# A change to a kernel

A Trainium2 kernel in Tile for eight cores. Each change is traced through the code before it is run; then its result is given, and at the end why.

## The inputs

From the reference program:

~~~python
kernel_name = 'mk_hybrid_d1_jaxref_r8_ac2b22'
~~~

The reference program's inputs, by name, type and shape, before any split over the cores:

~~~text
L0_attn_a_x: bfloat16 [4, 512, 128]
L0_attn_a_norm_weight: bfloat16 [128]
L0_attn_a_w_qkv: bfloat16 [384, 128]
L0_attn_a_temperature: bfloat16 [8, 1, 1]
L0_attn_a_w_out: bfloat16 [128, 128]
L0_attn_b_W_qkv: bfloat16 [128, 384]
L0_attn_b_b_qkv: bfloat16 [384]
L0_attn_b_W_proj: bfloat16 [128, 128]
L0_attn_b_b_proj: bfloat16 [128]
L0_ffn_router_w: bfloat16 [8, 128]
L0_ffn_actor_w1: bfloat16 [50, 128]
L0_ffn_actor_b1: bfloat16 [50]
L0_ffn_actor_w2: bfloat16 [6, 50]
L0_ffn_actor_b2: bfloat16 [6]
L0_ffn_gate_w: bfloat16 [8, 336, 128]
L0_ffn_up_w: bfloat16 [8, 336, 128]
L0_ffn_down_w: bfloat16 [8, 128, 336]
~~~

## The kernel

This version passes the check below. Parts that the changes do not touch are left out, as marked.

~~~python
import math
from concourse import bass, mybir
from concourse.masks import make_identity
from concourse.replica_groups import *
from concourse.libnrt import *
dt = mybir.dt
A = mybir.AluOpType
F = mybir.ActivationFunctionType
AX = mybir.AxisListType
BF, H16, F32 = dt.bfloat16, dt.float16, dt.float32
GRP = [list(range(8))]
NEG = -1e30
SC = 8 ** -0.5
T1, T2, T3, T4 = -math.log(9.0), -math.log(3.0), math.log(0.85 / 0.15), math.log(19.0)
GS = 2.0 ** -9
def input_shard_spec():
    c8 = ("core_a", "core_b", "hbm")
    return {
        "L0_attn_a_x": (("core_a", "core_b"), None, None),
        "L0_ffn_gate_w": (c8, None, None),
        "L0_ffn_up_w": (c8, None, None),
        "L0_ffn_down_w": (c8, None, None),
    }
def popc(m):
    return bin(m).count("1")
WARM = {}
class Filled:
    def __init__(self, eng):
        self.eng, self.n, self.src = eng, 0, None
    def ahead(self):
        for _ in range(WARM.get(self.n, 0) if self.src else 0):
            ps, a = self.src
            self.eng.matmul(ps[:], lhsT=a[:], rhs=a[:], start=True, stop=True)
        self.n += 1
    def matmul(self, *a, **k):
        self.ahead()
        return self.eng.matmul(*a, **k)
    def transpose(self, *a, **k):
        self.ahead()
        return self.eng.transpose(*a, **k)
def kernel(tc, ins, outs):
    nc = tc.nc
    V, S, P, T = nc.vector, nc.scalar, nc.gpsimd, Filled(nc.tensor)
    xin = ins["L0_attn_a_x"]
    out = outs[0]
    ET = mybir.EngineType
    with tc.sbuf_pool(name="c", bufs=1) as c, tc.sbuf_pool(name="w", bufs=2) as w, \
            tc.psum_pool(name="pt", bufs=3) as pt, tc.psum_pool(name="pg", bufs=2) as pg, \
            tc.psum_pool(name="pu", bufs=2) as pu, \
            tc.psum_pool(name="pw", bufs=1) as pw, \
            tc.manual_schedule(engines={ET.PE, ET.Activation, ET.DVE, ET.Pool}):
        def sb(shape, d, name):
            return c.tile(shape, d, name=name)
# ... lines 54 to 71 left out
        tp = ins["L0_attn_a_temperature"].rearrange("h a b -> h (a b)")
        L = nc.sync.dma_start
# ... lines 74 to 99 left out
        wps = pw.tile([128, 128], F32, name="wps")
        T.src = (wps, onesb)
        eps11 = sb([128, 1], F32, "eps11")
        V.memset(eps11[:], 1e-11)
        eps5 = sb([128, 1], F32, "eps5")
# ... lines 105 to 108 left out
        V.memset(zrow[:], 0.0)
        mhalf = sb([128, 2], F32, "mhalf")
        V.memset(mhalf[:], -0.5)
        w1p = sb([64, 128], BF, "w1p")
        V.memset(w1p[:], 0.0)
# ... lines 114 to 119 left out
        V.memset(pick[:, 50:51], 1.0 / 16)
        w2f = sb([128, 16], F32, "w2f")
        V.memset(w2f[:], 0.0)
        make_identity(nc, idh[:])
        mask = sb([128, 8, 16], F32, "mask")
        P.memset(mask[:], 0.0)
        P.affine_select(out=mask[:], in_=mask[:], compare_op=A.is_ge, fill=NEG, base=0,
                        pattern=[[-16, 8], [0, 16]], channel_multiplier=1)
        P.affine_select(out=mask[:], in_=mask[:], compare_op=A.is_ge, fill=NEG, base=15,
                        pattern=[[16, 8], [0, 16]], channel_multiplier=-1)
        idf = sb([128, 128], F32, "idf")
        P.tensor_copy(out=idf[:], in_=idb[:])
        tri = sb([128, 2, 8, 8], F32, "tri")
        P.memset(tri[:], 0.0)
        for e in range(1, 8):
            P.memset(tri[:, :, e, 0:e], 1.0)
        myg = sb([128, 336], BF, "myg")
        myu = sb([128, 336], BF, "myu")
        myd = sb([112, 3, 128], BF, "myd")
        psg = pt.tile([128, 336], BF, name="tp")
        for t in range(3):
            T.transpose(psg[:, t * 112:(t + 1) * 112], gw[:, t, :], idb[:112, :112])
        S.copy(out=myg[:], in_=psg[:])
        psu = pt.tile([128, 336], BF, name="tp")
        for t in range(3):
            T.transpose(psu[:, t * 112:(t + 1) * 112], uw[:, t, :], idb[:112, :112])
        psd = pg.tile([112, 3, 128], BF, name="g")
# ... lines 147 to 149 left out
        psw = pu.tile([128, 3, 128], BF, name="u")
# ... lines 151 to 160 left out
        V.tensor_copy(out=myu[:], in_=psu[:])
        lnv = sb([128, 4], F32, "lnv")
        S.activation(out=lnv[:], in_=mv[:, :, 1], func=F.Ln, scale=1.0 + 1e-6, bias=eps11[:])
        S.activation(out=rs[:], in_=lnv[:], func=F.Exp, scale=-0.5)
        S.copy(out=myd[:], in_=psd[:])
        for t in range(4):
# ... lines 167 to 169 left out
        P.tensor_copy(out=nw[:], in_=nwb[:])
        etmp = sb([128, 1], F32, "etmp")
        P.tensor_scalar(out=etmp[:], in0=tpb[:], scalar1=math.log(1.0 / GS), scalar2=None, op0=A.add)
        allg = sb([128, 8, 336], BF, "allg")
        allu = sb([128, 8, 336], BF, "allu")
        alld = sb([112, 8, 384], BF, "alld")
        with tc.collective(replica_groups=GRP, shared_outs=[allg[:], allu[:], alld[:]], sems=3) as cc:
            i1 = cc.remote_dma_broadcast_einops(allg[:], myg[:], remote_sem=cc.sems[0], repeat="R p f -> S p R f")
            P.tensor_copy(out=w1p[0:50, :], in_=w1[:])
            b1f = sb([128, 1], F32, "b1f")
# ... lines 180 to 188 left out
            cc.wait_inc(cc.sems[1], i2, acquire=[allu[:]])
            cc.wait_inc(cc.sems[2], i3, acquire=[alld[:]])
        idm = sb([128, 3, 128], BF, "idm")
        for i, cf in enumerate((2.0, 7.0, 5.0)):
# ... lines 193 to 198 left out
        S.activation(out=wT[:], in_=psw[:], func=F.Copy, scale=nw[:])
        G = pg.tile([128, 128], F32, name="g")
# ... lines 201 to 203 left out
        V.tensor_copy(out=zo[:], in_=z[:, bass.ds(hv * 2, 2), :])
        Gs = sb([128, 128], H16, "Gs")
        V.tensor_scalar(out=Gs[:], in0=G[:], scalar1=GS, scalar2=None, op0=A.mult)
        xo = sb([128, 2, 128], BF, "xo")
        V.tensor_copy(out=xo[:], in_=x4[:, bass.ds(hv * 2, 2), :])
        pso = pt.tile([128, 128], BF, name="tp")
        T.transpose(pso[:], wo[:], idb[:])
        pszo = pt.tile([128, 256], H16, name="tp")
        for j in range(2):
            T.transpose(pszo[:, j * 128:(j + 1) * 128], zo[:, j, :], idh[:])
        GW = pu.tile([128, 256], F32, name="u")
        T.matmul(GW[:], lhsT=Gs[:], rhs=wqkT, start=True, stop=True)
        zoT = sb([128, 256], H16, "zoT")
        S.copy(out=zoT[:], in_=pszo[:])
        prod = sb([128, 256], H16, "prod")
        V.tensor_tensor(out=prod[:], in0=GW[:], in1=wqkT, op=A.mult)
        gwk = sb([128, 128], H16, "gwk")
        S.copy(out=gwk[:], in_=GW[:, 128:256])
        NR = pg.tile([128, 130], F32, name="g")
        T.matmul(NR[:, 0:128], lhsT=onesh[:], rhs=prod[:, 128:256], start=True, stop=True)
        T.matmul(NR[:, 128:129], lhsT=prod[:, 0:128], rhs=onesh[:, 0:1], start=True, stop=True)
        SS = pu.tile([128, 128], F32, name="u")
        T.matmul(SS[:], lhsT=wT[:, 0, :], rhs=gwk[:], start=True, stop=True)
        nrm = sb([128, 130], F32, "nrm")
        V.tensor_scalar(out=nrm[:, 0:129], in0=NR[:, 0:129], scalar1=1e-24 * GS, scalar2=None, op0=A.max)
        psv = pt.tile([128, 256], F32, name="tp")
        T.matmul(psv[:], lhsT=wT[:, 2, :], rhs=zoT[:], start=True, stop=True)
        S.activation(out=nrm[:, 0:129], in_=nrm[:, 0:129], func=F.Ln, scale=1.0 / GS)
        rk = sb([128, 128], F32, "rk")
        rq = sb([128, 1], F32, "rq")
        S.activation(out=rk[:], in_=nrm[:, 0:128], func=F.Exp, scale=-0.5)
        S.activation(out=rq[:], in_=nrm[:, 128:129], func=F.Exp, scale=-0.5, bias=etmp[:])
        woT = sb([128, 128], H16, "woT")
        S.copy(out=woT[:], in_=pso[:])
        lg = sb([128, 128], F32, "lg")
        V.tensor_tensor(out=lg[:], in0=SS[:], in1=rk[:], op=A.mult)
        mx = sb([128, 1], F32, "mx")
        V.tensor_tensor_reduce(out=lg[:], in0=lg[:], in1=mask[:].rearrange("p a b -> p (a b)"), scale=1.0,
                               scalar=-3e38, op0=A.add, op1=A.max, accum_out=mx[:])
        nmx = sb([128, 1], F32, "nmx")
        V.tensor_scalar(out=nmx[:], in0=mx[:], scalar1=rq[:], scalar2=-1.0, op0=A.mult, op1=A.mult)
        at = sb([128, 128], F32, "at")
        sm = sb([128, 1], F32, "sm")
        vT = sb([128, 256], H16, "vT")
        S.copy(out=vT[:], in_=psv[:])
        S.activation(out=at[:], in_=lg[:], func=F.Exp, bias=nmx[:], scale=rq[:], accum_out=sm[:])
        psr = pt.tile([128, 72], BF, name="tp")
        T.transpose(psr[:, 0:64], w1p[:], idb[:64, :64])
        T.transpose(psr[:, 64:72], rw[:], idb[:8, :8])
        rwT = sb([128, 72], BF, "rwT")
        V.tensor_copy(out=rwT[:], in_=psr[:])
        V.reciprocal(out=sm[:], in_=sm[:])
        ath = sb([128, 128], H16, "ath")
        V.tensor_scalar(out=ath[:], in0=at[:], scalar1=sm[:], scalar2=None, op0=A.mult)
        ps2 = pt.tile([128, 8], F32, name="tp")
        for o in (0, 64):
            T.matmul(ps2[o:o + 64, :], lhsT=w2n[:], rhs=idf[0:8, 0:8], start=True, stop=False)
            T.matmul(ps2[o:o + 64, :], lhsT=pick[:], rhs=b2c[:], start=False, stop=True)
        V.tensor_copy(out=w2f[0:64, 0:8], in_=ps2[0:64, :])
        V.tensor_copy(out=w2f[64:128, 8:16], in_=ps2[64:128, :])
        Bp = pg.tile([128, 128], F32, name="g")
        T.matmul(Bp[:], lhsT=ath[:], rhs=woT[:], start=True, stop=True)
        Bh = sb([128, 128], H16, "Bh")
        V.tensor_copy(out=Bh[:], in_=Bp[:])
        x1 = [sb([128, 128], F32, f"x1_{j}") for j in range(2)]
        Y = [pu.tile([128, 128], F32, name="u") for _ in range(2)]
        for j in range(2):
            T.matmul(Y[j][:], lhsT=vT[:, j * 128:(j + 1) * 128], rhs=Bh[:], start=True, stop=True)
        def ln_rstd(x, n, j):
            m = sb([128, 2], F32, f"mv{n}{j}")
            st = sb([128, 6], F32, f"bst{n}{j}")
            v = sb([128, 1], F32, f"ve{n}{j}")
            r = sb([128, 1], F32, f"r{n}{j}")
            V.bn_stats(out=st[:], in_=x[:])
            V.bn_aggr(out=m[:], in_=st[:])
            V.tensor_scalar(out=v[:], in0=m[:, 1:2], scalar1=1e-5, scalar2=None, op0=A.add)
            P.tensor_tensor(out=r[:], in0=v[:], in1=mhalf[:, 0:1], op=A.pow)
            return m, r
        def norm(out, x, mr):
            V.tensor_scalar(out=out[:], in0=x[:], scalar1=mr[0][:, 0:1], scalar2=mr[1][:], op0=A.subtract, op1=A.mult)
        BL = [(e, t) for e in range(8) for t in range(3)]
        class FFN:
            def __init__(f, n):
                f.n = n
                f.zf, f.zT, f.zL, f.psz = [None] * 2, [None] * 2, [None] * 2, [None] * 2
                f.s = [[None] * 6, [None] * 6]
                f.h = [[None] * 6, [None] * 6]
                f.y = [[None] * 3, [None] * 3]
                f.pr = [[None] * 3, [None] * 3]
                f.O = [None] * 2
            def znorm(f, x, mr, j):
                n = f.n
                f.zf[j] = sb([128, 128], F32, f"zf{n}{j}")
                norm(f.zf[j], x, mr)
                f.psz[j] = pt.tile([128, 128], F32, name="tp")
                T.transpose(f.psz[j][:], f.zf[j][:], idf[:])
            def zevac(f, j, eng):
                f.zT[j] = sb([128, 128], H16, f"zT{f.n}{j}")
                (V.tensor_copy if eng is V else S.copy)(out=f.zT[j][:], in_=f.psz[j][:])
            def zlow(f, j):
                f.zL[j] = sb([128, 128], H16, f"zL{f.n}{j}")
                V.tensor_tensor(out=f.zL[j][:], in0=f.psz[j][:], in1=f.zT[j][:], op=A.subtract)
            def gate(f, j, q):
                g = pg.tile([128, 4, 128], F32, name="g")
                for i, (e, t) in enumerate(BL[4 * q:4 * q + 4]):
                    T.matmul(g[0:112, i, :], lhsT=allg[:, e, t * 112:(t + 1) * 112], rhs=f.zT[j][:], start=True, stop=True)
                f.s[j][q] = w.tile([112, 4, 128], H16, name=f"s{q % 4}")
                S.activation(out=f.s[j][q][:], in_=g[0:112], func=F.Silu)
            def router(f):
                R = pt.tile([128, 144], F32, name="tp")
                f.R = R
                for j in range(2):
                    for src, a, b in ((f.zT[j], True, False), (f.zL[j], False, True)):
                        T.matmul(R[j * 64:(j + 1) * 64, 16:144], lhsT=rwT[:, 0:64], rhs=src[:], start=a, stop=b)
                for j in range(2):
                    for src, a, b in ((f.zT[j], True, False), (f.zL[j], False, True)):
                        T.matmul(R[:, j * 8:(j + 1) * 8], lhsT=src[:], rhs=rwT[:, 64:72], start=a, stop=b)
            def router2(f):
                R = f.R
                a1 = w.tile([128, 128], F32, name="a1")
                V.tensor_scalar(out=a1[:], in0=R[:, 16:144], scalar1=b1f[:], scalar2=None, op0=A.add)
                lgt = w.tile([128, 2, 8], F32, name="lgt")
                V.tensor_copy(out=lgt[:], in_=R[:, 0:16].rearrange("p (a b) -> p a b", a=2))
                a2 = w.tile([128, 128], F32, name="a2")
                V.tensor_tensor(out=a2[:], in0=a1[:], in1=a1[:], op=A.mult)
                lm = w.tile([128, 2], F32, name="lm")
                V.reduce_max(out=lm[:], in_=lgt[:], axis=AX.X)
                V.scalar_tensor_tensor(out=a2[:], in0=a2[:], scalar=1.0 / 0.044715, in1=a1[:], op0=A.add, op1=A.mult)
                dd = w.tile([128, 2, 8], F32, name="dd")
                V.tensor_tensor(out=dd[:], in0=lgt[:], in1=lm[:].unsqueeze(2).to_broadcast([128, 2, 8]), op=A.subtract)
                th = w.tile([128, 128], F32, name="th")
                S.activation(out=th[:], in_=a2[:], func=F.Tanh, scale=0.044715 * math.sqrt(2.0 / math.pi))
                S.activation(out=dd[:], in_=dd[:], func=F.Tanh, scale=0.5)
                cmp = w.tile([128, 2, 8, 2, 8], F32, name="cmp")
                other = lgt[:].unsqueeze(2).to_broadcast([128, 2, 8, 8])
                mine = lgt[:].unsqueeze(3).to_broadcast([128, 2, 8, 8])
                V.tensor_tensor(out=cmp[:, :, :, 1, :], in0=other, in1=mine, op=A.is_equal)
                P.tensor_tensor(out=cmp[:, :, :, 1, :], in0=cmp[:, :, :, 1, :], in1=tri[:], op=A.mult)
                f.ge = w.tile([128, 128], F32, name="ge")
                V.scalar_tensor_tensor(out=f.ge[:], in0=th[:], scalar=1.0, in1=a1[:], op0=A.add, op1=A.mult)
                f.rank = w.tile([128, 2, 8], F32, name="rank")
                f.ex = w.tile([128, 2, 8], F32, name="ex")
                f.dd, f.cmp, f.other, f.mine = dd, cmp, other, mine
            def router3(f):
                dd, ex = f.dd, f.ex
                den = w.tile([128, 2, 8], F32, name="den")
                es = w.tile([128, 2], F32, name="es")
                kl = w.tile([128, 2, 8], F32, name="kl")
                km = w.tile([128, 2, 8], F32, name="km")
                ki = w.tile([128, 2, 8], dt.uint32, name="ki")
                kf = w.tile([128, 2], F32, name="kf")
                f.sc = sb([128, 2, 8], F32, f"sc{f.n}")
                KL = pt.tile([128, 2, 8], F32, name="tp")
                T.matmul(KL[:].rearrange("p j k -> p (j k)"), lhsT=f.ge[:], rhs=w2f[:], start=True, stop=True)
                V.tensor_scalar(out=den[:], in0=dd[:], scalar1=-1.0, scalar2=1.0, op0=A.mult, op1=A.add)
                V.tensor_tensor(out=f.cmp[:, :, :, 0, :], in0=f.other, in1=f.mine, op=A.is_gt)
                V.reciprocal(out=den[:], in_=den[:])
                V.scalar_tensor_tensor(out=ex[:], in0=dd[:], scalar=1.0, in1=den[:], op0=A.add, op1=A.mult)
                f.st = (kl, km, ki, kf, es, KL)
            def router4(f):
                ex = f.ex
                kl, km, ki, kf, es, KL = f.st
                V.tensor_scalar(out=kl[:], in0=KL[:], scalar1=30.0, scalar2=-30.0, op0=A.min, op1=A.max)
                V.reduce_sum(out=es[:], in_=ex[:], axis=AX.X)
                for j in range(2):
                    V.max(out=km[:, j, :], in_=kl[:, j, :])
                V.reciprocal(out=es[:], in_=es[:])
                for j in range(2):
                    V.max_index(out=ki[:, j, :], in_max=km[:, j, :], in_values=kl[:, j, :])
                V.tensor_tensor(out=ex[:], in0=ex[:], in1=es[:].unsqueeze(2).to_broadcast([128, 2, 8]), op=A.mult)
                V.tensor_copy(out=kf[:], in_=ki[:, :, 0])
                V.reduce_sum(out=f.rank[:], in_=f.cmp[:].rearrange("p a e c f -> p a e (c f)"), axis=AX.X)
                for j in range(2):
                    V.scalar_tensor_tensor(out=f.sc[:, j, :], in0=f.rank[:, j, :], scalar=kf[:, j:j + 1], in1=ex[:, j, :],
                                           op0=A.is_le, op1=A.mult)
            def up(f, j, q, evac=False):
                u = pu.tile([128, 4, 128], F32, name="u")
                for i, (e, t) in enumerate(BL[4 * q:4 * q + 4]):
                    T.matmul(u[0:112, i, :], lhsT=allu[:, e, t * 112:(t + 1) * 112], rhs=f.zT[j][:], start=True, stop=True)
                h = w.tile([112, 4, 128], H16, name=f"h{q % 2}")
                if evac:
                    uc = w.tile([112, 4, 128], H16, name="uc")
                    S.copy(out=uc[:], in_=u[0:112])
                    V.tensor_tensor(out=h[:], in0=f.s[j][q][:], in1=uc[:], op=A.mult)
                else:
                    V.tensor_tensor(out=h[:], in0=f.s[j][q][:], in1=u[0:112], op=A.mult)
                f.h[j][q] = h
            GR = ((0, 4), (4, 7), (7, 8))
            def down(f, j, q):
                for i, (e, t) in enumerate(BL[4 * q:4 * q + 4]):
                    k = next(i for i, (a, b) in enumerate(f.GR) if a <= e < b)
                    if t == 0 and e == f.GR[k][0]:
                        if k == 2:
                            f.O[j] = pt.tile([128, 128], F32, name="tp")
                        f.y[j][k] = pt.tile([128, f.GR[k][1] - e, 128], F32, name="tp")
                    T.matmul(f.y[j][k][:, e - f.GR[k][0], :], lhsT=f.h[j][q][:, i, :], rhs=alld[:, e, t * 128:(t + 1) * 128],
                             start=(t == 0), stop=(t == 2))
            def weigh(f, j, k):
                a, b = f.GR[k]
                n = b - a
                f.pr[j][k] = w.tile([128, n, 128], H16, name=f"pr{k}")
                V.tensor_tensor(out=f.pr[j][k][:], in0=f.y[j][k][:], in1=f.sc[:, j, a:b].unsqueeze(2).to_broadcast([128, n, 128]), op=A.mult)
            def add(f, j, k):
                a, b = f.GR[k]
                for i in range(b - a):
                    T.matmul(f.O[j][:], lhsT=idh[:], rhs=f.pr[j][k][:, i, :], start=(k == 0 and i == 0), stop=(k == 1 and i == b - a - 1))
            def close(f, j, out, x):
                t = w.tile([128, 128], F32, name="xo7")
                V.tensor_tensor(out=t[:], in0=x[:], in1=f.O[j][:], op=A.add)
                V.scalar_tensor_tensor(out=out[:], in0=f.y[j][2][:, 0, :], scalar=f.sc[:, j, 7:8], in1=t[:], op0=A.mult, op1=A.add)
            def run(f, steps, hooks):
                ops = {"G": f.gate, "U": f.up, "D": f.down, "W": f.weigh, "A": f.add}
                for st in steps.split():
                    if st[0] in ops:
                        ops[st[0]](int(st[1]), int(st[2]), *([True] if st[3:] == "e" else []))
                    elif st in hooks:
                        hooks[st]()
                    else:
                        getattr(f, st)()
        V.tensor_tensor(out=x1[0][:], in0=Y[0][:], in1=xo[:, 0, :], op=A.add)
        m2 = sb([128, 2, 2], F32, "m2")
        s2 = sb([128, 2, 6], F32, "s2")
        V.bn_stats(out=s2[:, 0, :], in_=x1[0][:])
        V.tensor_tensor(out=x1[1][:], in0=Y[1][:], in1=xo[:, 1, :], op=A.add)
        V.bn_aggr(out=m2[:, 0, :], in_=s2[:, 0, :])
        V.bn_stats(out=s2[:, 1, :], in_=x1[1][:])
        V.bn_aggr(out=m2[:, 1, :], in_=s2[:, 1, :])
        l2 = sb([128, 2], F32, "l2")
        r2 = sb([128, 2], F32, "r2")
        S.activation(out=l2[:], in_=m2[:, :, 1], func=F.Ln, bias=eps5[:])
        S.activation(out=r2[:], in_=l2[:], func=F.Exp, scale=-0.5)
        S.preload_act_table_set("silu_and_others")
        mr0, mr1 = [(m2[:, j, :], r2[:, j:j + 1]) for j in range(2)]
        wbT = sb([128, 3, 128], BF, "wbT")
        AV = sb([128, 2, 128], H16, "AV")
# ... lines 439 to 441 left out
        psb = pt.tile([128, 3, 128], BF, name="tp")
        for k in range(3):
            T.transpose(psb[:, k, :], wb[:, k, :], idb[:])
        V.tensor_copy(out=wbT[:], in_=psb[:])
        psF = pg.tile([128, 388], F32, name="g")
# ... lines 447 to 449 left out
        psB = psF[:, 0:132]
        T.matmul(psB[:, 0:1], lhsT=wbT[:, 1, :], rhs=bq3[:, 0:1], start=True, stop=True)
        T.matmul(psB[:, 1:2], lhsT=wbT[:, 0, :], rhs=bq3[:, 1:2], start=True, stop=True)
        T.matmul(psB[:, 2:3], lhsT=bqb[:, 0, :], rhs=bq3[:, 1:2], start=True, stop=True)
        T.matmul(psB[:, 4:132], lhsT=bqb[:, 1, :], rhs=wp[:], start=True, stop=False)
        T.matmul(psB[:, 4:132], lhsT=onesb[0:1, :], rhs=bp[:], start=False, stop=True)
        f1 = FFN(1)
        f1.znorm(x1[0], mr0, 0)
        f1.znorm(x1[1], mr1, 1)
        S.copy(out=AV[:], in_=psA)
        S.copy(out=ub[:], in_=psB[:, 0:3])
        S.copy(out=wqbk[:], in_=psB[:, 1:2])
        S.copy(out=bvp[:], in_=psB[:, 4:132])
        f1.zevac(0, V)
        f1.zlow(0)
        f1.zevac(1, V)
        f1.zlow(1)
        x2 = [sb([128, 128], F32, f"x2_{j}") for j in range(2)]
        x2b = [sb([128, 128], F32, f"x2b_{j}") for j in range(2)]
        z3 = [sb([128, 128], H16, f"z3_{j}") for j in range(2)]
# ... lines 470 to 472 left out
        cs8 = [sb([128, 1], F32, f"cs8_{j}") for j in range(2)]
        vv = sb([128, 4, 128], H16, "vv")
        xx = [sb([128, 4, 128], H16, f"xx_{j}") for j in range(2)]
        mrb = [None, None]
        def b_ln(j):
            f1.close(j, x2[j], x1[j])
            mrb[j] = ln_rstd(x2[j], "b", j)
            P.tensor_tensor(out=x2b[j][:], in0=x2[j][:], in1=bvp[:], op=A.add)
        def b_z(j):
            norm(z3[j], x2[j], mrb[j])
            ps = pg.tile([128, 128], H16, name="g")
            T.transpose(ps[:], z3[j][:], idh[:])
            V.tensor_copy(out=zb[j][:], in_=ps[:])
            with tc.collective(replica_groups=GRP, shared_outs=[zp[j][:]], sems=1, alternate_barrier_sems=True) as cc:
                for arm in tc.SwitchCoreId([ET.Pool], n=128):
                    me = arm.logical % 8
                    base = arm.logical - me
                    tgt = logical_to_physical_core_id(base + (me ^ 1))
                    pa = PhysicalAddress.from_phys(tgt, node_id=arm.pa.node_id)
                    mk = get_dma_mask_from_physical(arm.pa.phys, pa.phys)
                    cc.remote_dma(zp[j][:], zb[j][:], remote_sem=cc.sems[0], pid=pa.pnc, routing_id=pa.rid, dma_engine_mask=mk)
                cc.wait_inc(cc.sems[0], popc(mk), acquire=[zp[j][:]])
        def b_q(j):
            ps = pg.tile([128, 132], F32, name="g")
            T.matmul(ps[:, 0:128], lhsT=AV[:, 0, :], rhs=zb[j][:], start=True, stop=True)
            T.matmul(ps[:, 128:129], lhsT=zb[j][:], rhs=wqbk[:], start=True, stop=True)
            V.tensor_scalar(out=qa[j][:], in0=ps[:, 0:128], scalar1=ub[:, 0:1], scalar2=None, op0=A.add)
            V.tensor_scalar(out=cs8[j][:], in0=ps[:, 128:129], scalar1=ub[:, 2:3], scalar2=SC, op0=A.add, op1=A.mult)
        def b_v(t, zz):
            ps = pg.tile([128, 128], F32, name="g")
            T.matmul(ps[:], lhsT=zz[:], rhs=AV[:, 1, :], start=True, stop=True)
            S.copy(out=vv[:, t, :], in_=ps[:])
        def b_s(j, ts):
            sp = pg.tile([128, 4, 128], F32, name="g")
            for t in ts:
                T.matmul(sp[:, t, :], lhsT=qa[j][:], rhs=(zb if t % 2 == 0 else zp)[t // 2][:], start=True, stop=True)
            a, b = ts[0], ts[-1] + 1
            S.activation(out=xx[j][:, a:b, :], in_=sp[:, a:b, :], func=F.Identity, scale=SC, bias=cs8[j][:])
        TH = ((T1, A.is_ge, 0.5, 0), (T2, A.is_ge, 0.0, 1), (T3, A.is_gt, 0.0, 2), (T4, A.is_gt, 0.0, 2))
        def b_ind(j, ts):
            a, b = ts[0], ts[-1] + 1
            r = []
            for i, (th, op, ad, im) in enumerate(TH):
                ind = w.tile([128, 4, 128], BF, name=f"ind{i}")
                V.tensor_scalar(out=ind[:, a:b, :], in0=xx[j][:, a:b, :], scalar1=th, scalar2=ad, op0=op, op1=A.add)
                r.append(ind)
            return r
        def b_mm(mp, r, ts):
            a, b = ts[0], ts[-1] + 1
            for i, (th, op, ad, im) in enumerate(TH):
                T.matmul(mp[:, a:b, :], lhsT=idm[:, im, :], rhs=r[i][:, a:b, :], start=(i == 0), stop=(i == 3))
        f1.run("G00 G01 router U00 router2 G02 U01e G03 router3 U02e D00 G04 router4 U03 D01 G05 U04e D02 G10 W00 U05 D03 G11 "
               "U10e D04 G12 U11 D05 W01 A00 A01 G13 U12e b_ln0 D10 G14 U13 D11 G15 U14e D12 pre W10 U15e D13 b_z0 D14 D15 W11 "
               "A10 A11 b_q0 b_v0",
               {"pre": lambda: S.preload_act_table_set("natural_log_exp_and_others"),
                "b_ln0": lambda: b_ln(0), "b_z0": lambda: b_z(0), "b_q0": lambda: b_q(0),
                "b_v0": lambda: (b_v(0, zb[0]), b_v(1, zp[0]))})
        b_ln(1)
        b_s(0, [0, 1])
        r0 = b_ind(0, [0, 1])
        mp0 = pu.tile([128, 4, 128], F32, name="u")
        b_mm(mp0, r0, [0, 1])
# ... lines 535 to 537 left out
        b_s(0, [2, 3])
        r0 = b_ind(0, [2, 3])
        b_s(1, [0, 1, 2, 3])
        b_mm(mp0, r0, [2, 3])
        b_v(3, zp[1])
        mp1 = pu.tile([128, 4, 128], F32, name="u")
        mps = [mp0, mp1]
        x3 = [sb([128, 128], F32, f"x3_{j}") for j in range(2)]
        pe, ss = [None] * 2, [None] * 2
        def b_exp(j):
            f = w.tile([128, 512], F32, name="f")
            fm = w.tile([128, 1], F32, name="fm")
            V.tensor_tensor_reduce(out=f[:], in0=mps[j][:].rearrange("p a b -> p (a b)"), in1=xx[j][:].rearrange("p a b -> p (a b)"),
                                   scale=1.0, scalar=-3e38, op0=A.mult, op1=A.max, accum_out=fm[:])
            V.tensor_scalar(out=fm[:], in0=fm[:], scalar1=-0.1, scalar2=None, op0=A.mult)
            pe[j] = w.tile([128, 4, 128], H16, name="pe")
            ss[j] = w.tile([128, 1], F32, name="ss")
            S.activation(out=pe[j][:].rearrange("p a b -> p (a b)"), in_=f[:], func=F.Exp, scale=0.1, bias=fm[:], accum_out=ss[j][:])
        def b_out(j):
            V.reciprocal(out=ss[j][:], in_=ss[j][:])
            ps = pt.tile([128, 4, 128], H16, name="tp")
            for t in range(4):
                T.transpose(ps[:, t, :], pe[j][:, t, :], idh[:])
            pT = w.tile([128, 4, 128], H16, name="pT")
            V.tensor_copy(out=pT[:], in_=ps[:])
            ac = pg.tile([128, 128], F32, name="g")
            for t in range(4):
                T.matmul(ac[:], lhsT=pT[:, t, :], rhs=vv[:, t, :], start=(t == 0), stop=(t == 3))
            V.scalar_tensor_tensor(out=x3[j][:], in0=ac[:], scalar=ss[j][:], in1=x2b[j][:], op0=A.mult, op1=A.add)
        b_exp(0)
        r1 = b_ind(1, [0, 1, 2, 3])
        b_mm(mp1, r1, [0, 1, 2, 3])
        b_out(0)
        b_exp(1)
        S.preload_act_table_set("silu_and_others")
        mr0 = ln_rstd(x3[0], "f2", 0)
        b_out(1)
        f2 = FFN(2)
        f2.znorm(x3[0], mr0, 0)
        f2.zevac(0, S)
        f2.zlow(0)
        mr1 = ln_rstd(x3[1], "f2", 1)
        f2.run("G00 G01 U00", {})
        f2.znorm(x3[1], mr1, 1)
        f2.zevac(1, S)
        f2.zlow(1)
        x4o = [sb([128, 128], BF, f"x4o_{j}") for j in range(2)]
        ov = out.rearrange("b (p h j) c -> p j h b c", h=2, j=2)
        def fin(j):
            f2.close(j, x4o[j], x3[j])
            with tc.collective(replica_groups=GRP, shared_outs=[allx[j][:]], sems=1, alternate_barrier_sems=True) as cc:
                for arm in tc.SwitchCoreId([ET.Pool], n=128):
                    me = arm.logical % 8
                    base = arm.logical - me
                    pa = PhysicalAddress.from_phys(logical_to_physical_core_id(base), node_id=arm.pa.node_id)
                    if me == 0:
                        tot = 0
                        for r in range(1, 8):
                            tot += popc(get_dma_mask_from_physical(logical_to_physical_core_id(base + r), pa.phys))
                        cc.wait_entry_barrier(synchronizes=[allx[j][:]])
                        cc.wait_inc(cc.sems[0], tot, acquire=[allx[j][:]])
                    else:
                        mk = get_dma_mask_from_physical(arm.pa.phys, pa.phys)
                        cc.remote_dma(allx[j][:, me, :], x4o[j][:], remote_sem=cc.sems[0], pid=pa.pnc, routing_id=pa.rid, dma_engine_mask=mk)
            nc.sync.dma_start(out=ov[:, j, 0, 0], in_=x4o[j][:])
            ax = allx[j][:].rearrange("p (b h) c -> p h b c", h=2)
            nc.scalar.dma_start(out=ov[:, j, 1], in_=ax[:, 1])
            nc.sync.dma_start(out=ov[:, j, 0, 1:4], in_=ax[:, 0, 1:4])
        f2.run("G02 U01 router router2 G03 U02e D00 router3 G04 U03 router4 D01 G05 U04e D02 G10 W00 U05 D03 G11 "
               "U10e D04 G12 U11 D05 W01 A00 A01 G13 U12e D10 G14 U13 fin0 D11 G15 U14e D12 U15e D13 W10 "
               "D14 D15 W11 A10 A11 ", {"fin0": lambda: fin(0)})
        fin(1)
~~~

## The check

Each version is built for the chip and then run in the instruction-level simulator with its race detector on. The run must end, and the outputs must be finite and agree with the reference within bounds. A version can fail by a data race, a semaphore race, a deadlock, NaN or inf, wrong values, a read of memory that it has not written, or a refusal by the build. The simulator fills memory that was never written with NaN and refuses most reads of bytes that still belong to an earlier tile. Tile gives a tile its slot at its first write; tiles of one tag take their slots in the order in which the code first writes them, while other ready work may be reordered; a deadlock over slots is found when the kernel is built. The race detector takes semaphore waits and drains, with what follows from them, as order. Queue order serves between TensorE's matmuls and transposes, except in the row-tile case below; on another engine it does not order a compute instruction's write after an earlier compute instruction's read, whatever the distance. It also counts as data races, when nothing orders them, two engines on one PSUM bank and 32-partition quadrant, reads included; two matmuls from different row tiles of one tiling mode into one bank and quadrant; and two Pool instructions in which different Q7 cores both read or both write the same 16 partitions, the cores being counted from each operand's start partition. A wait on an engine's compute instruction covers its earlier compute instructions. Most reads of SBUF or PSUM bytes last written under another tensor's name are refused, padding included.

## Change 1, to the kernel above

~~~diff
--- before.py
+++ after.py
@@ -269,15 +269,19 @@
         Y = [pu.tile([128, 128], F32, name="u") for _ in range(2)]
         for j in range(2):
             T.matmul(Y[j][:], lhsT=vT[:, j * 128:(j + 1) * 128], rhs=Bh[:], start=True, stop=True)
-        def ln_rstd(x, n, j):
+        def ln_rstd(x, n, j, act=False):
             m = sb([128, 2], F32, f"mv{n}{j}")
             st = sb([128, 6], F32, f"bst{n}{j}")
             v = sb([128, 1], F32, f"ve{n}{j}")
             r = sb([128, 1], F32, f"r{n}{j}")
             V.bn_stats(out=st[:], in_=x[:])
             V.bn_aggr(out=m[:], in_=st[:])
-            V.tensor_scalar(out=v[:], in0=m[:, 1:2], scalar1=1e-5, scalar2=None, op0=A.add)
-            P.tensor_tensor(out=r[:], in0=v[:], in1=mhalf[:, 0:1], op=A.pow)
+            if act:
+                S.activation(out=v[:], in_=m[:, 1:2], func=F.Ln, bias=eps5[:])
+                S.activation(out=r[:], in_=v[:], func=F.Exp, scale=-0.5)
+            else:
+                V.tensor_scalar(out=v[:], in0=m[:, 1:2], scalar1=1e-5, scalar2=None, op0=A.add)
+                P.tensor_tensor(out=r[:], in0=v[:], in1=mhalf[:, 0:1], op=A.pow)
             return m, r
         def norm(out, x, mr):
             V.tensor_scalar(out=out[:], in0=x[:], scalar1=mr[0][:, 0:1], scalar2=mr[1][:], op0=A.subtract, op1=A.mult)
@@ -318,69 +322,68 @@
                 for j in range(2):
                     for src, a, b in ((f.zT[j], True, False), (f.zL[j], False, True)):
                         T.matmul(R[:, j * 8:(j + 1) * 8], lhsT=src[:], rhs=rwT[:, 64:72], start=a, stop=b)
-            def router2(f):
-                R = f.R
-                a1 = w.tile([128, 128], F32, name="a1")
-                V.tensor_scalar(out=a1[:], in0=R[:, 16:144], scalar1=b1f[:], scalar2=None, op0=A.add)
-                lgt = w.tile([128, 2, 8], F32, name="lgt")
-                V.tensor_copy(out=lgt[:], in_=R[:, 0:16].rearrange("p (a b) -> p a b", a=2))
-                a2 = w.tile([128, 128], F32, name="a2")
-                V.tensor_tensor(out=a2[:], in0=a1[:], in1=a1[:], op=A.mult)
+            def ra(f):
+                f.a1 = w.tile([128, 128], F32, name="a1")
+                V.tensor_scalar(out=f.a1[:], in0=f.R[:, 16:144], scalar1=b1f[:], scalar2=None, op0=A.add)
+                f.lgt = w.tile([128, 2, 8], F32, name="lgt")
+                V.tensor_copy(out=f.lgt[:], in_=f.R[:, 0:16].rearrange("p (a b) -> p a b", a=2))
+                f.a2 = w.tile([128, 128], F32, name="a2")
+                V.tensor_tensor(out=f.a2[:], in0=f.a1[:], in1=f.a1[:], op=A.mult)
+                f.cmp = w.tile([128, 2, 8, 2, 8], F32, name="cmp")
+                other = f.lgt[:].unsqueeze(2).to_broadcast([128, 2, 8, 8])
+                mine = f.lgt[:].unsqueeze(3).to_broadcast([128, 2, 8, 8])
+                P.tensor_tensor(out=f.cmp[:, :, :, 1, :], in0=other, in1=mine, op=A.is_equal)
+                P.tensor_tensor(out=f.cmp[:, :, :, 1, :], in0=f.cmp[:, :, :, 1, :], in1=tri[:], op=A.mult)
+                P.tensor_tensor(out=f.cmp[:, :, :, 0, :], in0=other, in1=mine, op=A.is_gt)
+            def rb(f):
                 lm = w.tile([128, 2], F32, name="lm")
-                V.reduce_max(out=lm[:], in_=lgt[:], axis=AX.X)
-                V.scalar_tensor_tensor(out=a2[:], in0=a2[:], scalar=1.0 / 0.044715, in1=a1[:], op0=A.add, op1=A.mult)
-                dd = w.tile([128, 2, 8], F32, name="dd")
-                V.tensor_tensor(out=dd[:], in0=lgt[:], in1=lm[:].unsqueeze(2).to_broadcast([128, 2, 8]), op=A.subtract)
-                th = w.tile([128, 128], F32, name="th")
-                S.activation(out=th[:], in_=a2[:], func=F.Tanh, scale=0.044715 * math.sqrt(2.0 / math.pi))
-                S.activation(out=dd[:], in_=dd[:], func=F.Tanh, scale=0.5)
-                cmp = w.tile([128, 2, 8, 2, 8], F32, name="cmp")
-                other = lgt[:].unsqueeze(2).to_broadcast([128, 2, 8, 8])
-                mine = lgt[:].unsqueeze(3).to_broadcast([128, 2, 8, 8])
-                V.tensor_tensor(out=cmp[:, :, :, 1, :], in0=other, in1=mine, op=A.is_equal)
-                P.tensor_tensor(out=cmp[:, :, :, 1, :], in0=cmp[:, :, :, 1, :], in1=tri[:], op=A.mult)
+                V.reduce_max(out=lm[:], in_=f.lgt[:], axis=AX.X)
+                V.scalar_tensor_tensor(out=f.a2[:], in0=f.a2[:], scalar=1.0 / 0.044715, in1=f.a1[:], op0=A.add, op1=A.mult)
+                f.dd = w.tile([128, 2, 8], F32, name="dd")
+                V.tensor_tensor(out=f.dd[:], in0=f.lgt[:], in1=lm[:].unsqueeze(2).to_broadcast([128, 2, 8]), op=A.subtract)
+            def rc(f):
+                f.th = w.tile([128, 128], F32, name="th")
+                S.activation(out=f.th[:], in_=f.a2[:], func=F.Tanh, scale=0.044715 * math.sqrt(2.0 / math.pi))
+                S.activation(out=f.dd[:], in_=f.dd[:], func=F.Tanh, scale=0.5)
+            def rd(f):
                 f.ge = w.tile([128, 128], F32, name="ge")
-                V.scalar_tensor_tensor(out=f.ge[:], in0=th[:], scalar=1.0, in1=a1[:], op0=A.add, op1=A.mult)
-                f.rank = w.tile([128, 2, 8], F32, name="rank")
+                V.scalar_tensor_tensor(out=f.ge[:], in0=f.th[:], scalar=1.0, in1=f.a1[:], op0=A.add, op1=A.mult)
+                den = w.tile([128, 2, 8], F32, name="den")
                 f.ex = w.tile([128, 2, 8], F32, name="ex")
-                f.dd, f.cmp, f.other, f.mine = dd, cmp, other, mine
-            def router3(f):
-                dd, ex = f.dd, f.ex
-                den = w.tile([128, 2, 8], F32, name="den")
-                es = w.tile([128, 2], F32, name="es")
-                kl = w.tile([128, 2, 8], F32, name="kl")
-                km = w.tile([128, 2, 8], F32, name="km")
+                V.tensor_scalar(out=den[:], in0=f.dd[:], scalar1=-1.0, scalar2=1.0, op0=A.mult, op1=A.add)
+                V.reciprocal(out=den[:], in_=den[:])
+                V.scalar_tensor_tensor(out=f.ex[:], in0=f.dd[:], scalar=1.0, in1=den[:], op0=A.add, op1=A.mult)
+            def kl(f):
+                f.KL = pt.tile([128, 2, 8], F32, name="tp")
+                T.matmul(f.KL[:].rearrange("p j k -> p (j k)"), lhsT=f.ge[:], rhs=w2f[:], start=True, stop=True)
+            def re(f):
+                f.es = w.tile([128, 2], F32, name="es")
+                f.kx = w.tile([128, 2, 8], F32, name="kl")
+                f.km = w.tile([128, 2, 8], F32, name="km")
+                V.reduce_sum(out=f.es[:], in_=f.ex[:], axis=AX.X)
+                V.tensor_scalar(out=f.kx[:], in0=f.KL[:], scalar1=30.0, scalar2=-30.0, op0=A.min, op1=A.max)
+                V.reciprocal(out=f.es[:], in_=f.es[:])
+                for j in range(2):
+                    V.max(out=f.km[:, j, :], in_=f.kx[:, j, :])
+            def rf(f):
                 ki = w.tile([128, 2, 8], dt.uint32, name="ki")
-                kf = w.tile([128, 2], F32, name="kf")
+                f.kf = w.tile([128, 2], F32, name="kf")
+                for j in range(2):
+                    V.max_index(out=ki[:, j, :], in_max=f.km[:, j, :], in_values=f.kx[:, j, :])
+                V.tensor_tensor(out=f.ex[:], in0=f.ex[:], in1=f.es[:].unsqueeze(2).to_broadcast([128, 2, 8]), op=A.mult)
+                V.tensor_copy(out=f.kf[:], in_=ki[:, :, 0])
+            def rg(f):
+                rank = w.tile([128, 2, 8], F32, name="rank")
                 f.sc = sb([128, 2, 8], F32, f"sc{f.n}")
-                KL = pt.tile([128, 2, 8], F32, name="tp")
-                T.matmul(KL[:].rearrange("p j k -> p (j k)"), lhsT=f.ge[:], rhs=w2f[:], start=True, stop=True)
-                V.tensor_scalar(out=den[:], in0=dd[:], scalar1=-1.0, scalar2=1.0, op0=A.mult, op1=A.add)
-                V.tensor_tensor(out=f.cmp[:, :, :, 0, :], in0=f.other, in1=f.mine, op=A.is_gt)
-                V.reciprocal(out=den[:], in_=den[:])
-                V.scalar_tensor_tensor(out=ex[:], in0=dd[:], scalar=1.0, in1=den[:], op0=A.add, op1=A.mult)
-                f.st = (kl, km, ki, kf, es, KL)
-            def router4(f):
-                ex = f.ex
-                kl, km, ki, kf, es, KL = f.st
-                V.tensor_scalar(out=kl[:], in0=KL[:], scalar1=30.0, scalar2=-30.0, op0=A.min, op1=A.max)
-                V.reduce_sum(out=es[:], in_=ex[:], axis=AX.X)
+                V.reduce_sum(out=rank[:], in_=f.cmp[:].rearrange("p a e c f -> p a e (c f)"), axis=AX.X)
                 for j in range(2):
-                    V.max(out=km[:, j, :], in_=kl[:, j, :])
-                V.reciprocal(out=es[:], in_=es[:])
-                for j in range(2):
-                    V.max_index(out=ki[:, j, :], in_max=km[:, j, :], in_values=kl[:, j, :])
-                V.tensor_tensor(out=ex[:], in0=ex[:], in1=es[:].unsqueeze(2).to_broadcast([128, 2, 8]), op=A.mult)
-                V.tensor_copy(out=kf[:], in_=ki[:, :, 0])
-                V.reduce_sum(out=f.rank[:], in_=f.cmp[:].rearrange("p a e c f -> p a e (c f)"), axis=AX.X)
-                for j in range(2):
-                    V.scalar_tensor_tensor(out=f.sc[:, j, :], in0=f.rank[:, j, :], scalar=kf[:, j:j + 1], in1=ex[:, j, :],
+                    V.scalar_tensor_tensor(out=f.sc[:, j, :], in0=rank[:, j, :], scalar=f.kf[:, j:j + 1], in1=f.ex[:, j, :],
                                            op0=A.is_le, op1=A.mult)
             def up(f, j, q, evac=False):
                 u = pu.tile([128, 4, 128], F32, name="u")
                 for i, (e, t) in enumerate(BL[4 * q:4 * q + 4]):
                     T.matmul(u[0:112, i, :], lhsT=allu[:, e, t * 112:(t + 1) * 112], rhs=f.zT[j][:], start=True, stop=True)
-                h = w.tile([112, 4, 128], H16, name=f"h{q % 2}")
+                h = w.tile([112, 4, 128], H16, name=f"h{q % 3}")
                 if evac:
                     uc = w.tile([112, 4, 128], H16, name="uc")
                     S.copy(out=uc[:], in_=u[0:112])
@@ -388,26 +391,30 @@
                 else:
                     V.tensor_tensor(out=h[:], in0=f.s[j][q][:], in1=u[0:112], op=A.mult)
                 f.h[j][q] = h
-            GR = ((0, 4), (4, 7), (7, 8))
+            GR = (((0, 4), (4, 8)), ((0, 4), (4, 7), (7, 8)))
             def down(f, j, q):
                 for i, (e, t) in enumerate(BL[4 * q:4 * q + 4]):
-                    k = next(i for i, (a, b) in enumerate(f.GR) if a <= e < b)
-                    if t == 0 and e == f.GR[k][0]:
-                        if k == 2:
-                            f.O[j] = pt.tile([128, 128], F32, name="tp")
-                        f.y[j][k] = pt.tile([128, f.GR[k][1] - e, 128], F32, name="tp")
-                    T.matmul(f.y[j][k][:, e - f.GR[k][0], :], lhsT=f.h[j][q][:, i, :], rhs=alld[:, e, t * 128:(t + 1) * 128],
+                    k = next(i for i, (a, b) in enumerate(f.GR[j]) if a <= e < b)
+                    a, b = f.GR[j][k]
+                    if t == 0 and e == a:
+                        f.y[j][k] = pt.tile([128, b - a, 128], F32, name="tp")
+                    T.matmul(f.y[j][k][:, e - a, :], lhsT=f.h[j][q][:, i, :], rhs=alld[:, e, t * 128:(t + 1) * 128],
                              start=(t == 0), stop=(t == 2))
             def weigh(f, j, k):
-                a, b = f.GR[k]
+                a, b = f.GR[j][k]
                 n = b - a
                 f.pr[j][k] = w.tile([128, n, 128], H16, name=f"pr{k}")
                 V.tensor_tensor(out=f.pr[j][k][:], in0=f.y[j][k][:], in1=f.sc[:, j, a:b].unsqueeze(2).to_broadcast([128, n, 128]), op=A.mult)
             def add(f, j, k):
-                a, b = f.GR[k]
+                a, b = f.GR[j][k]
+                if k == 0:
+                    f.O[j] = pt.tile([128, 128], F32, name="tp")
                 for i in range(b - a):
                     T.matmul(f.O[j][:], lhsT=idh[:], rhs=f.pr[j][k][:, i, :], start=(k == 0 and i == 0), stop=(k == 1 and i == b - a - 1))
             def close(f, j, out, x):
+                if j == 0:
+                    V.tensor_tensor(out=out[:], in0=x[:], in1=f.O[j][:], op=A.add)
+                    return
                 t = w.tile([128, 128], F32, name="xo7")
                 V.tensor_tensor(out=t[:], in0=x[:], in1=f.O[j][:], op=A.add)
                 V.scalar_tensor_tensor(out=out[:], in0=f.y[j][2][:, 0, :], scalar=f.sc[:, j, 7:8], in1=t[:], op0=A.mult, op1=A.add)
@@ -476,7 +483,7 @@
         mrb = [None, None]
         def b_ln(j):
             f1.close(j, x2[j], x1[j])
-            mrb[j] = ln_rstd(x2[j], "b", j)
+            mrb[j] = ln_rstd(x2[j], "b", j, j == 1)
             P.tensor_tensor(out=x2b[j][:], in0=x2[j][:], in1=bvp[:], op=A.add)
         def b_z(j):
             norm(z3[j], x2[j], mrb[j])
@@ -509,10 +516,11 @@
             a, b = ts[0], ts[-1] + 1
             S.activation(out=xx[j][:, a:b, :], in_=sp[:, a:b, :], func=F.Identity, scale=SC, bias=cs8[j][:])
         TH = ((T1, A.is_ge, 0.5, 0), (T2, A.is_ge, 0.0, 1), (T3, A.is_gt, 0.0, 2), (T4, A.is_gt, 0.0, 2))
-        def b_ind(j, ts):
+        def b_ind(j, ts, sel=range(4)):
             a, b = ts[0], ts[-1] + 1
             r = []
-            for i, (th, op, ad, im) in enumerate(TH):
+            for i in sel:
+                th, op, ad, im = TH[i]
                 ind = w.tile([128, 4, 128], BF, name=f"ind{i}")
                 V.tensor_scalar(out=ind[:, a:b, :], in0=xx[j][:, a:b, :], scalar1=th, scalar2=ad, op0=op, op1=A.add)
                 r.append(ind)
@@ -521,9 +529,8 @@
             a, b = ts[0], ts[-1] + 1
             for i, (th, op, ad, im) in enumerate(TH):
                 T.matmul(mp[:, a:b, :], lhsT=idm[:, im, :], rhs=r[i][:, a:b, :], start=(i == 0), stop=(i == 3))
-        f1.run("G00 G01 router U00 router2 G02 U01e G03 router3 U02e D00 G04 router4 U03 D01 G05 U04e D02 G10 W00 U05 D03 G11 "
-               "U10e D04 G12 U11 D05 W01 A00 A01 G13 U12e b_ln0 D10 G14 U13 D11 G15 U14e D12 pre W10 U15e D13 b_z0 D14 D15 W11 "
-               "A10 A11 b_q0 b_v0",
+        f1.run("G00 G01 router U00 ra G02 U01e rb G03 U02e rc D00 rd G04 U03e D01 kl G05 U04 re D02 G10 U05e rf D03 G11 "
+               "U10 rg D04 G12 U11e W00 D05 G13 U12e W01 D10 G14 U13e A00 A01 D11 b_ln0 G15 U14 D12 pre U15 D13 W10 D14 b_z0 D15 W11  A10 A11 b_q0 b_v0",
                {"pre": lambda: S.preload_act_table_set("natural_log_exp_and_others"),
                 "b_ln0": lambda: b_ln(0), "b_z0": lambda: b_z(0), "b_q0": lambda: b_q(0),
                 "b_v0": lambda: (b_v(0, zb[0]), b_v(1, zp[0]))})
@@ -540,6 +547,7 @@
         b_s(1, [0, 1, 2, 3])
         b_mm(mp0, r0, [2, 3])
         b_v(3, zp[1])
+        r1 = b_ind(1, [0, 1, 2, 3], (0, 1))
         mp1 = pu.tile([128, 4, 128], F32, name="u")
         mps = [mp0, mp1]
         x3 = [sb([128, 128], F32, f"x3_{j}") for j in range(2)]
@@ -553,33 +561,39 @@
             pe[j] = w.tile([128, 4, 128], H16, name="pe")
             ss[j] = w.tile([128, 1], F32, name="ss")
             S.activation(out=pe[j][:].rearrange("p a b -> p (a b)"), in_=f[:], func=F.Exp, scale=0.1, bias=fm[:], accum_out=ss[j][:])
-        def b_out(j):
+        pTs = [None] * 2
+        def b_t(j):
             V.reciprocal(out=ss[j][:], in_=ss[j][:])
             ps = pt.tile([128, 4, 128], H16, name="tp")
             for t in range(4):
                 T.transpose(ps[:, t, :], pe[j][:, t, :], idh[:])
-            pT = w.tile([128, 4, 128], H16, name="pT")
-            V.tensor_copy(out=pT[:], in_=ps[:])
+            pTs[j] = w.tile([128, 4, 128], H16, name="pT")
+            V.tensor_copy(out=pTs[j][:], in_=ps[:])
+        def b_out(j):
             ac = pg.tile([128, 128], F32, name="g")
             for t in range(4):
-                T.matmul(ac[:], lhsT=pT[:, t, :], rhs=vv[:, t, :], start=(t == 0), stop=(t == 3))
+                T.matmul(ac[:], lhsT=pTs[j][:, t, :], rhs=vv[:, t, :], start=(t == 0), stop=(t == 3))
             V.scalar_tensor_tensor(out=x3[j][:], in0=ac[:], scalar=ss[j][:], in1=x2b[j][:], op0=A.mult, op1=A.add)
         b_exp(0)
-        r1 = b_ind(1, [0, 1, 2, 3])
+        r1 += b_ind(1, [0, 1, 2, 3], (2, 3))
         b_mm(mp1, r1, [0, 1, 2, 3])
+        b_exp(1)
+        b_t(0)
         b_out(0)
-        b_exp(1)
+        f2 = FFN(2)
+        mr0 = ln_rstd(x3[0], "f2", 0, True)
         S.preload_act_table_set("silu_and_others")
-        mr0 = ln_rstd(x3[0], "f2", 0)
+        f2.znorm(x3[0], mr0, 0)
+        f2.zevac(0, V)
+        b_t(1)
+        f2.run("G00 G01", {})
         b_out(1)
-        f2 = FFN(2)
-        f2.znorm(x3[0], mr0, 0)
-        f2.zevac(0, S)
         f2.zlow(0)
         mr1 = ln_rstd(x3[1], "f2", 1)
-        f2.run("G00 G01 U00", {})
+        f2.run("U00", {})
         f2.znorm(x3[1], mr1, 1)
-        f2.zevac(1, S)
+        f2.run("U01e", {})
+        f2.zevac(1, V)
         f2.zlow(1)
         x4o = [sb([128, 128], BF, f"x4o_{j}") for j in range(2)]
         ov = out.rearrange("b (p h j) c -> p j h b c", h=2, j=2)
@@ -601,9 +615,8 @@
                         cc.remote_dma(allx[j][:, me, :], x4o[j][:], remote_sem=cc.sems[0], pid=pa.pnc, routing_id=pa.rid, dma_engine_mask=mk)
             nc.sync.dma_start(out=ov[:, j, 0, 0], in_=x4o[j][:])
             ax = allx[j][:].rearrange("p (b h) c -> p h b c", h=2)
-            nc.scalar.dma_start(out=ov[:, j, 1], in_=ax[:, 1])
+            (nc.sync if j == 0 else nc.scalar).dma_start(out=ov[:, j, 1], in_=ax[:, 1])
             nc.sync.dma_start(out=ov[:, j, 0, 1:4], in_=ax[:, 0, 1:4])
-        f2.run("G02 U01 router router2 G03 U02e D00 router3 G04 U03 router4 D01 G05 U04e D02 G10 W00 U05 D03 G11 "
-               "U10e D04 G12 U11 D05 W01 A00 A01 G13 U12e D10 G14 U13 fin0 D11 G15 U14e D12 U15e D13 W10 "
-               "D14 D15 W11 A10 A11 ", {"fin0": lambda: fin(0)})
+        f2.run("G02 router ra rb G03 U02e rc D00 rd G04 U03e D01 kl G05 U04 re D02 G10 U05e rf D03 G11 "
+               "U10 rg D04 G12 U11e W00 D05 G13 U12e W01 D10 G14 U13e A00 A01 D11  G15 U14 D12  U15 D13 W10 D14 fin0 D15 W11  A10 A11 ", {"fin0": lambda: fin(0)})
         fin(1)
~~~

### Trace

**1. Hunks.**
- `ln_rstd` gains `act`: Ln and Exp on ScalarE in place of the VectorE add and the Pool pow.
- `router2` to `router4` become `ra`, `rb`, `rc`, `rd`, `kl`, `re`, `rf`, `rg`; the compares into `cmp` go to Pool.
- `h` has three tags instead of two.
- `GR` is per j: two groups of four for j=0, 4/3/1 for j=1. `O` is now taken in `add`, and `close` is shorter for j=0.
- `b_ln(1)` uses `act`; `b_ind` gets `sel`; the `f1.run` order is new.
- `b_out` is split into `b_t` and `b_out`; the order around f2's start changes.
- One output DMA for j=0 moves from the scalar to the sync queue; the `f2.run` order is new.

**2. Strings and dispatch.** `run` sends first letters G, U, D, W, A to `ops`, and the rest to hooks or `getattr`. `ra` to `rg` and `kl` start with other letters. Does an attribute hide a method? The tile of name "kl" is stored as `f.kx` and the PSUM tile as `f.KL`, so `f.kl` stays a method. f1 holds G, U and D 00–05 and 10–15 once each, plus four W and four A. f2 has G00, G01, U00 and U01e issued beforehand, and its string supplies the others. Nothing is doubled or lost.

**3. Slots of "tp" (3 banks).** The compute engines keep the written order, so a deadlock needs a first write placed before the last reader of the slot it takes. In f1 the first writes are R, y00, KL, y01, y10, O0, y11, y12, O1. Rotated over three slots:
- R s0, y00 s1, KL s2: the earlier `psb`, `psz0` and `psz1` were read by the wbT copy, `zevac` and `zlow` before `router`.
- y01 first occurs at block 12 (e=4, t=0), so D03, in s0. R is read in `ra`, earlier.
- y10 at D10 in s1: W00 stands before `D05 G13 U12e W01 D10`.
- O0 at A00 in s2: KL was read in `re`.
- y11 at D13 in s0: W01 is earlier.
- y12 at D15 (block 21, e=7) in s1: W10 follows D13 and precedes D15.
- O1 at A10 in s2: O0 is read by `close` in `b_ln0`, after D11.

In f2 the only difference is that `fin0` closes O0 after D14, still before A10. Every release precedes its claimant, by rotation or from a free pool.

**4. "tp" between the layers.** The order is ps(0) in `b_t(0)`, psz of j=0, ps(1), psz of j=1, R. `zlow(0)` now comes after `b_t(1)`, so psz0 lives longer. psz0 and ps(1) hold two slots; psz1 takes the third or a freed one, ps(0) having been copied to pT. By R, both `zlow` calls have been issued. This fits.

**5. Other tags.** `h{q % 3}` has two slots each: h0 goes 00, 03, 10, 13. U10 needs D00 and U13 needs D03; both come earlier. U14 needs D04 and U15 needs D05, likewise earlier. For `s`, G10 needs U00, G14 needs U04, G15 needs U05: all earlier. For "g", `ac` of j=1 follows G00 and G01, whose Silu reads are already issued. For "u", f2's U00 comes after both `b_exp` calls, which read mp0 and mp1. `pe`, `ss`, `f`, `fm` and `pT` each have two slots for j=0 and 1. The third `ind0` needs the first `b_mm`, earlier. `pr1` holds 4 or 3 blocks; a tag's slot is sized to the largest.

**6. Data order in the router.** W00 reads `sc`: `rg` precedes it in both strings. `kl` reads `ge` from `rd`. `rg` reads `cmp`: halves 1 and 0 are both written by Pool in `ra`, and half 1 is then multiplied by `tri`. Does Pool read something unfit? `lgt` and `tri` are SBUF tiles, and the PSUM tile R is read by VectorE only. Consecutive Pool instructions all start at partition 0, so core k touches the same 16 partitions each time; the cross-core staleness in the Trainium skill's GPSIMD engine reference does not arise here. Whether Pool accepts `is_equal` and `is_gt` in a tensor_tensor the Trainium skill does not say; Pool already takes `is_ge` in `affine_select` and `pow` in a tensor_tensor. A small refusal risk stays.

**7. Accumulation in PSUM.** For j=0 the second y is [128,4,128] F32, 2048 bytes, exactly one bank. Groups in it run e by e: t=0 starts, t=2 stops, and e+1 starts only after e ends. A start clears the written-bits of the whole bank, as the Trainium skill's PSUM page says, but the earlier groups are finished. O starts at k=0, i=0 and stops on the last block of k=1: eight blocks for j=0, seven for j=1. Expert 7 of j=1 is added in `close` from `y[1][2]`; for j=0 it is in `pr1`, so `x + O` is complete. A bank shared by two engines: PE finishes y before `weigh`, and O before `close`, each a tracked dependency on the same tile.

**8. ScalarE functions.** `b_ln(1)` comes after `pre`, which loads the set with Ln and Exp, and no G follows `pre` in f1. `ln_rstd(x3[0], "f2", 0, True)` stands before the silu preload; `x3[1]` uses Pool. `eps5` is already the Ln bias for `l2`; its fill line is left out. The formula exp(-0.5·ln(var+eps)) equals the pow. The new route errs by some hundreds of ULP at most in fp32, below the H16 rounding of z3. Could a threshold or a rank flip? Layer f1 already takes this route for `r2`, so only a near tie would notice.

**9. Indicators.** `r1` gets items 0 and 1 after `b_s(1, ...)` has written `xx[1]`, then `r1 +=` appends 2 and 3, so `r[i]` in `b_mm` matches TH[i]. `mp1` is first written there, and `b_exp(1)` follows it.

**10. f2's start.** `zT[0]` is written by VectorE before G00. U01e needs only `zT[0]` and `s[0][1]`, present. `router` follows `zevac(1)` and `zlow(1)`. `x3[1]` is written in `b_out(1)` before its `ln_rstd`.

**11. Collectives and DMA.** The order `b_z` 0, `b_z` 1, `fin` 0, `fin` 1 is the same for every core, with the same counts and alternation (the second `b_z` sits in left-out lines). The moved DMA reads `allx[0]` through the same acquire and writes a slice of `ov` disjoint from its two neighbours. No wait is taken away.

**12. Space.** The extra `h` tag takes 2 KiB per partition and the wider `pr1` 512 bytes. The total cannot be formed from the printed lines, and the growth is small.

**13. Weighing.** No certain fault was found. The riskiest new access is y12 and O1 claiming the "tp" slots at D15 and A10; W10 before D15, and `b_ln0`/`fin0` before A10, close it. What remains is a Pool compare being refused or a near tie in values. The forecast is a pass.

Verdict before the run: it passes the check (chance of passing: 85 in 100).

### Result

The version was refused by the build.

~~~text
AssertionError: tensor_tensor on nc.gpsimd: is_equal with in0 dt.float32, in1 dt.float32 and out dt.float32 has no Pool-engine datapath: with a floating-point out the Pool engine runs only pow, or add, subtract and mult on floating-point inputs (neuron-cc: NCC_IBIR766 "the Pool engine only supports pow/add/subtract/mult for float TensorTensor", or NCC_IXCG966 / NCC_IXCG083 when in0 is a 32- or 64-bit integer); use nc.vector.tensor_tensor
~~~

## Trying a fix

The message refuses a `tensor_tensor` on `nc.gpsimd` whose op is `is_equal`, with both inputs and the output float32; for a floating-point output Pool has only pow, add, subtract and mult. That is the compare in `ra` from `other` and `mine` into half 1 of `cmp`, which the change moved from VectorE to `P`. Step 6 left this acceptance open, and `pow` and `affine_select` were no evidence for it. The `is_gt` into half 0, two lines below, is the same slip and would be refused next. Both compares need VectorE, as the message advises, and can stay at their new place in `ra`. The mult by `tri` between them is in Pool's list, as are the pow in `ln_rstd` and the add into `x2b`, so these stay.

~~~diff
--- before.py
+++ after.py
@@ -333,7 +333,7 @@
                 other = f.lgt[:].unsqueeze(2).to_broadcast([128, 2, 8, 8])
                 mine = f.lgt[:].unsqueeze(3).to_broadcast([128, 2, 8, 8])
-                P.tensor_tensor(out=f.cmp[:, :, :, 1, :], in0=other, in1=mine, op=A.is_equal)
+                V.tensor_tensor(out=f.cmp[:, :, :, 1, :], in0=other, in1=mine, op=A.is_equal)
                 P.tensor_tensor(out=f.cmp[:, :, :, 1, :], in0=f.cmp[:, :, :, 1, :], in1=tri[:], op=A.mult)
-                P.tensor_tensor(out=f.cmp[:, :, :, 0, :], in0=other, in1=mine, op=A.is_gt)
+                V.tensor_tensor(out=f.cmp[:, :, :, 0, :], in0=other, in1=mine, op=A.is_gt)
             def rb(f):
                 lm = w.tile([128, 2], F32, name="lm")
~~~

No printed Pool `tensor_tensor` with a compare remains. Pool's mult waits for VectorE's `is_equal`, the `is_gt` writes the other half of `cmp`, and `rg` reads both after they are written, as in the passing kernel. No tile, slot or byte is added. The remaining risk is a fault elsewhere in the large change that the refusal hid, such as the space for the third `h` tag; the slot orders recount cleanly, so a pass is likely. Chance of passing: 87 in 100.

The patched version passed the check.

The run confirms that the build takes both compares on VectorE and Pool's mult by `tri` between them; the patched version passed the check and was not run on a chip. The patch cures the fault and gives up one part of the change, the move of the two compares to Pool. The `is_gt` on Pool was not built alone, so its refusal rests on the message's rule.

## Why change 1 failed

The deciding rule comes from the build's message: whether Pool runs a tensor_tensor depends on its operation together with its dtypes, and a compare with a floating-point output is outside what it runs.

In the kernel before the change the choice of engine protected these lines: `router2` and `router3` issued both compares as `V.tensor_tensor`, and Pool did only the multiply by `tri`.

On a chip. The build refuses this version, so no program exists and nothing reaches a chip.

The trace in hindsight. Step 6 went wrong. It saw the place and closed it as "A small refusal risk stays", leaning on an instruction of another kind and on an operation that the rule allows by name.

The printed code held a hint: every printed Pool tensor_tensor before the change used pow, mult or add, while both compares into `cmp` ran on VectorE, `is_equal` directly before a Pool mult on the same bytes. That suggests the limit without stating it. Step 13 named the "tp" slots as the riskiest access although an operation new to its engine stood open.

In step 8, "some hundreds of ULP at most" has no support for Ln: the Trainium skill's ScalarE page measures Exp at up to 165 ULP, and that figure does not carry over to another function. The tag orders of steps 3 to 5 and the 2 KiB and 512 bytes of step 12 hold on a recount, and the patched version passed with them unchanged.

To carry over. When a change moves a tensor_tensor to Pool, check its operation together with its input and output dtypes: with a floating-point output only pow, or add, subtract and mult on floating-point inputs, pass the build. A compare accepted by another Pool instruction is no evidence.
